# A change to a kernel

A Trainium2 kernel in raw Bass. Each change is traced through the code before it is run; then its result is given, and at the end why.

## The inputs

The reference program's inputs, by name, type and shape:

~~~text
x: float32 [32, 128, 128]
ctx_1024: float32 [32, 128, 128]
mask_Bx1xSxS2_ff0: float32 [32, 1, 128, 128]
mask_Bx1xSxS2_ik1: int32 [32, 1, 128, 128]
L0_xattn_wo_w: float32 [128, 128]
L0_xattn_wo_b: float32 [128]
L0_ffn_Wr: float32 [128, 8]
L0_ffn_br: float32 [8]
L0_ffn_W1: float32 [8, 128, 512]
L0_ffn_b1: float32 [8, 512]
L0_ffn_W2: float32 [8, 512, 128]
L0_ffn_b2: float32 [8, 128]
L1_xattn_wq: float32 [128, 128]
L1_xattn_wk: float32 [128, 128]
L1_xattn_wv: float32 [128, 128]
L1_xattn_wo: float32 [128, 128]
L1_xattn_bq: float32 [128]
L1_xattn_bk: float32 [128]
L1_xattn_bv: float32 [128]
L1_xattn_bo: float32 [128]
L1_ffn_clip_x: float32 [1]
L1_ffn_clip_down: float32 [1]
L1_ffn_w_gate: float32 [352, 128]
L1_ffn_w_up: float32 [352, 128]
L1_ffn_w_down: float32 [128, 352]
L2_xattn_Wq: float32 [128, 128]
L2_xattn_bq: float32 [128]
L2_xattn_Wk: float32 [128, 128]
L2_xattn_bk: float32 [128]
L2_xattn_Wv: float32 [128, 128]
L2_xattn_bv: float32 [128]
L2_xattn_Wo: float32 [128, 128]
L2_xattn_bo: float32 [128]
L2_ffn_slot_init: float32 [64, 128]
L2_ffn_slot_scale: float32 [64, 1]
L2_ffn_w1: float32 [64, 256]
L2_ffn_b1: float32 [64]
L2_ffn_w2: float32 [64, 64]
L2_ffn_b2: float32 [64]
L2_ffn_gru_wih: float32 [384, 128]
L2_ffn_gru_whh: float32 [384, 128]
L2_ffn_gru_bih: float32 [384]
L2_ffn_gru_bhh: float32 [384]
L2_ffn_wv: float32 [128, 128]
L2_ffn_bv: float32 [128]
L2_ffn_wo: float32 [128, 128]
L2_ffn_bo: float32 [128]
L2_ffn_tau: float32 [1]
L3_xattn_Wq: float32 [128, 1024]
L3_xattn_Wkv: float32 [128, 2048]
L3_xattn_Wout: float32 [1024, 128]
L3_xattn_bout: float32 [128]
L3_ffn_sw1: float32 [128, 256]
L3_ffn_sw2: float32 [128, 256]
L3_ffn_sw3: float32 [256, 128]
L3_ffn_ew1: float32 [8, 128, 256]
L3_ffn_ew2: float32 [8, 128, 256]
L3_ffn_ew3: float32 [8, 256, 128]
L3_ffn_rw: float32 [128, 8]
L3_ffn_rb: float32 [8]
~~~

## The kernel

This version passes the check below. Parts that the changes do not touch are left out, as marked.

~~~python
from contextlib import ExitStack
import concourse.bass as bass
import numpy as np
from concourse import mybir
F32 = mybir.dt.float32
BF16 = mybir.dt.bfloat16
F16 = mybir.dt.float16
I32 = mybir.dt.int32
ALU = mybir.AluOpType
ACT = mybir.ActivationFunctionType
AX = mybir.AxisListType.X
RMAX = bass.bass_isa.ReduceOp.max
P = 128
B, S, D = 32, 128, 128
G = 4
NG = B // G
T = G * S
H = 16
DH = D // H
DH3 = 64
IC3 = H * DH3 // P
BLK = 8
NU = G * H // BLK
E0, HID0 = 8, 512
C0 = HID0 // P
E3, HID3 = 8, 256
C3 = HID3 // P
# ... lines 28 to 52 left out
NT = 2 * T // P + E0 - 1
NQ = (NT + 3) // 4
PB = 2 * G
# ... lines 56 to 58 left out
NWS = 4
# ... lines 60 to 68 left out
WT3 = 3 * HID3
NW3 = 4
SHARED = 4 * IC3 * D
# ... lines 72 to 77 left out
def build(nc, x_d, ctx_d, ctxT_d, mask0_d, mask1_d, w_d, r_d, rank_d, we0_d, we3_d, big3_d, wg_d, wu_d, wd_d, out_d):
    with ExitStack() as stack:
# ... lines 80 to 85 left out
        big = sb("big", [P, max(BIG0, BIG3)])
# ... lines 87 to 96 left out
        half = sb("half", [P, G])
# ... lines 98 to 108 left out
        yTm = sb("yTm", [P, T])
# ... lines 110 to 137 left out
        gates = sb("gates", [P, PB, E0])
        gs = sb("gs", [P, 4 * G])
        ps = stack.enter_context(nc.psum_tensor("ps", [P, 8, 512], F32))
# ... lines 141 to 148 left out
        def tiles(k, n=D):
            return ps[:, k, 0:G * n].rearrange("p (b n) -> p b n", b=G)
# ... lines 151 to 174 left out
        shared3 = big[:, SHARED:SLOTS3].rearrange("p (w c m) -> p w c m", w=3, c=C3)
        ws3 = big[:, SLOTS3:XS3].rearrange("p (s n) -> p s n", s=NW3)
        w3 = ws3[:, :, :].rearrange("p s (w c m) -> p s w c m", w=3, c=C3)
# ... lines 178 to 182 left out
        out_stored = sem("out_stored")
# ... lines 184 to 200 left out
        loaded = [isem(f"loaded_{n}") for n in range(2)]
# ... lines 202 to 224 left out
        experts = Stream("experts", None, expert_y, yTm)
# ... lines 226 to 247 left out
        weights_loaded = [isem(f"weights_loaded_{n}") for n in range(NWS)]
        moe = {name: isem(f"moe_{name}") for name in
               ["sel", "rank", "index", "tiles", "scattered", "gathered", "sorted_loaded", "xT_psum", "xT", "turned_back",
                "stored", "first_added", "b2_added", "logits", "logit_row", "shifted", "gate_exp", "gates", "gateT_psum", "gateT", "hid_psum",
                "hid_act", "hid_dve", "expert", "combined", "b2_psum", "silu", "gated"]}
# ... lines 253 to 288 left out
        def router_dve(v, link, bias, sel, bank=7, n=1):
            v.wait_ge(moe["logits"], n)
            v.tensor_tensor(lg[:, :, :], tiles(bank, E0), row_bcast(bias, G), ALU.add).then_inc(moe["logit_row"], 1)
# ... lines 292 to 330 left out
        def quad(q, tiles=NT):
# ... lines 332 to 372 left out
            v.tensor_scalar(sort.tile_e, n_before, float(E0 - 1), None, ALU.min).then_inc(moe["tiles"], 1)
# ... lines 374 to 379 left out
        with nc.Block() as block:
# ... lines 381 to 405 left out
            def _(v):
# ... lines 407 to 413 left out
                for t in range(7):
                    m, n = (P, FF1) if t == 6 else (CH1[t % 3][1], D)
                    src = hT[0:m, t, 0:n]
                    scale = usc[0:m, t - 3:t - 2] if 3 <= t < 6 else (gsc[0:m, t:t + 1] if t < 3 else sc[0:m, 0:1])
# ... lines 418 to 478 left out
        assert [s.num for s in counted] == list(range(first, last + 1))
# ... lines 480 to 539 left out
        def x_group(g):
            return x_all[:, bass.ds(g * G, G), :]
        front.y, late.y, last_ln.y = front_y, y, y
        with nc.Block() as block:
# ... lines 544 to 566 left out
                        sp.wait_ge(moe["tiles"], g + 1)
# ... lines 568 to 911 left out
            def _(v):
# ... lines 913 to 936 left out
                def combine(g):
                    x = x_group(g)
                    v.wait_ge(moe["gathered"], 16 * 2 * G * (g + 1))
                    v.wait_ge(moe["b2_added"], g + 1)
                    for b in range(G):
                        m = v.scalar_tensor_tensor(x[:, b, :], yg0[:, b, :], sort0[g // 2].gab[:, g % 2 * G + b:g % 2 * G + b + 1], x[:, b, :], ALU.mult,
                                                   ALU.add)
                    m.then_inc(moe["first_added"], 1)
                    v.wait_ge(moe["first_added"], g + 1)
                    for b in range(G):
                        m = v.scalar_tensor_tensor(x[:, b, :], yg0[:, G + b, :],
                                                   sort0[g // 2].gab[:, PB + g % 2 * G + b:PB + g % 2 * G + b + 1],
                                                   x[:, b, :], ALU.mult, ALU.add)
                    m.then_inc(moe["combined"], 1)
                    v.wait_ge(moe["combined"], g + 1)
# ... lines 952 to 1025 left out
                        v.tensor_tensor(x_group(g), tiles(6), x_group(g), ALU.add).then_inc(moe["b2_added"], 1)
# ... lines 1027 to 1083 left out
        with nc.Block() as block:
# ... lines 1085 to 1129 left out
            def _(a):
# ... lines 1131 to 1150 left out
                for j in range(NG):
# ... lines 1152 to 1155 left out
                    for c, (at, m) in enumerate(CH1):
                        if c == NC1 - 1 and j + 1 < NG:
                            turned(j + 1)
                        a.wait_ge(moe["hid_psum"], j * NC1 + c + 1)
                        if j:
                            a.wait_ge(moe["hid_dve"], (j - 1) * NC1 + c + 1)
                        a.activation(hT[0:m, c, :], ps[0:m, c, :], ACT.Silu, scale=gsc[0:m, c:c + 1])\
                            .then_inc(moe["silu"], 1)
                a.activation(sc[:, 14:15], sc[:, 6:7], ACT.Exp)
            @block.vector
            def _(v):
                link = linker(v, steps)
                def spread_max(n, parts):
                    link(v.tensor_reduce(sc[:, 8:9], parts, AX, ALU.max))
                    v.tensor_scalar(spread, ones[:, :], sc[:, 8:9], None, ALU.mult).then_inc(max_spread, 1)
# ... lines 1171 to 1182 left out
                v.tensor_scalar(usc[:, :], usc[:, :], sc[:, 10:11], None, ALU.mult).then_inc(scales, 1)
                v.wait_ge(scales, 2)
                clipped(0)
                for j, g in enumerate(FF_ORDER):
                    if j + 1 < NG:
                        clipped(j + 1)
                    for c, (at, m) in enumerate(CH1):
                        v.wait_ge(moe["silu"], j * NC1 + c + 1)
                        v.scalar_tensor_tensor(h_all[0:m, g * NC1 + c, :], ps[0:m, 3 + c, :], usc[0:m, c:c + 1],
                                               hT[0:m, c, :], ALU.mult, ALU.mult).then_inc(moe["hid_dve"], 1)
                    for c, (at, m) in enumerate(CH1):
                        v.wait_ge(moe["hid_dve"], j * NC1 + c + 1)
# ... lines 1195 to 1200 left out
        FILL = 3
        L2_AT = [[NU * g + u if g < FILL else NU * FILL + 2 * NU * (g - FILL) + 2 * u for u in range(NU)] for g in range(NG)]
        L3_AT = [[L2_AT[FILL][0] + 1 + 2 * IC3 * g + 2 * c for c in range(IC3)] for g in range(NG)]
# ... lines 1204 to 1207 left out
        units = sorted([(L2_AT[g][u], 2, g, u) for g in range(NG) for u in range(NU)] +
# ... lines 1209 to 1211 left out
        TAIL = units[-1][0] + 5
        QK_AT, V_AT, OUT_AT = {}, {}, {}
        for g in range(NG):
            for c, at in enumerate(L3_AT[g]):
                QK_AT[at - 3] = (g, c)
                V_AT[at - 2] = (g, c)
                if c % 2:
                    OUT_AT[at + (4 if (g, c) != (NG - 1, IC3 - 1) else 3)] = (g, c)
        def find(times, hs):
            for g, at in enumerate(times):
                if at == hs:
                    return g
            return None
        def pro_at(hs, offset):
            return find([at[0] + offset for at in L2_AT], hs)
        def slot_at(hs, offset):
# ... lines 1228 to 1233 stand in the diff
        WINDOW = 16
        TABLE = [(0, 0, "hidden", 0), (0, 2, "hidden", 1), (1, 1, "hidden", 2), (2, 0, "hidden", 3), (2, 2, "turn", 0),
                 (3, 0, "hidden", 4), (4, 0, "hidden", 5), (4, 2, "hidden", 6), (5, 1, "hidden", 7), (5, 2, "turn", 1),
                 (6, 0, "hidden", 8), (7, 0, "hidden", 9), (7, 2, "hidden", 10), (8, 1, "hidden", 11), (8, 2, "turn", 2),
                 (9, 0, "hidden", 12), (10, 0, "hidden", 13), (11, 0, "hidden", 14), (12, 0, "hidden", 15),
                 (12, 2, "turn", 3), (13, 0, "hidden", 16), (14, 0, "hidden", 17), (15, 0, "hidden", 18)]
# ... lines 1240 to 1259 stand in the diff
                pe_items.setdefault((hs, place), []).append((g, kind, i))
                act_items.setdefault((hs, 2 if place == 2 else 1), []).append((g, kind, i))
                if kind == "hidden":
                    dve_items.setdefault((hs + 1, 1) if place == 2 else (hs, 2), []).append((g, kind, i))
                    out = (hs + 1, 2 if place == 2 else 1)
                    pe_items.setdefault(out, []).insert(0, (g, "output", i))
                    if ends_quad(i) and i >= NSH:
                        act_items.setdefault((hs + 1, 2), []).append((g, "back", quad_of(i) - 1))
                    if i == NSH - 1:
# ... lines 1269 to 1275 stand in the diff
        MOE_FROM = tiles_from[0]
        alternating = [n for n, unit in enumerate(units) if unit[0] < MOE_FROM]
        def score_bank(n):
            return BANK_X if n in alternating and n % 2 else 0
# ... lines 1280 to 1283 left out
        x_last = {BANK_X: (att_b["exps"], 2 * x_before_moe), 0: (att_b["exps"], 2 * len(units)), 1: (att_b["exps"], 2 * len(units)), BANK_T: (att_b["p_lo"], len(units))}
        z_last = {BANK_Z: (att_b["exps"], 2 * x_before_moe), BANK_A: (att_b["k3_col"], NG * IC3)}
        uses = 0
        for hs, place, item in order:
            g, kind, i = item
            if kind in ("turn", "hidden"):
                bank = TAIL_BANKS[uses % len(TAIL_BANKS)] if hs >= TAIL else BANK_X
# ... lines 1291 to 1293 left out
            elif i == 0 or (i >= NSH and (i - NSH) % 4 == 0):
                q = quad_of(i)
                bank = BANK_A if hs >= TAIL and (NQ + 1) * g + q & 1 else BANK_Z
# ... lines 1297 to 1304 left out
        def slot512(n, count=1):
            return h_all[:, n:n + count, :].rearrange("p a t -> p (a t)")
# ... lines 1307 to 1331 left out
        hnT = slot512(10)[:, 0:256]
        aT = slot512(10)[:, 256:512].rearrange("p (q t) -> p q t", q=2)
        sval = ou[:, :].rearrange("p (q n) -> p q n", q=2)
        yT3 = [slot512(11), slot512(12)]
        q3 = [slot512(13), slot512(14)]
        k3 = [slot512(15), slot512(16)]
        v3 = [slot512(17), slot512(18)]
        oT3 = [slot512(19), slot512(20), slot512(21)]
        expert_y = by_batch(slot512(22))
        ys3 = [by_batch(slot512(23)), big[:, YS1:YS1 + T].rearrange("p (t d) -> p t d", t=4)]
        hid = [hT[:, k // 2, 256 * (k % 2):256 * (k % 2) + 256] for k in range(4)]
        u3 = [hT[:, 2, 0:256], hT[:, 2, 256:512]]
# ... lines 1344 to 1349 stand in the diff
        n2 = dict(att_b)
        with nc.Block() as block:
            @block.sync
# ... lines 1353 to 1363 stand in the diff
                for hs in range(FIRST, LAST + 1):
                    g = pro_at(hs, -12)
                    if g:
                        sp.wait_ge(quantised, 6 * g)
                        sp.dma_start(hbuf[:, 0:NC1 - 1, :], h_d[g][:, 0:NC1 - 1, :]).then_inc(h_loaded, 16)
# ... lines 1369 to 1376 left out
                    if g is not None:
                        if g >= 2:
                            sp.wait_ge(n2["v_row"], IC3 * (g - 1))
                            sp.wait_ge(n2["k3_col"], IC3 * (g - 1))
                        sp.dma_start(ctx3[g % 2], ctxT_d[:, g * T:(g + 1) * T]).then_inc(loaded[g % 2], 16)
                    g = moe_at(hs, 6)
# ... lines 1383 to 1388 stand in the diff
                        if g:
                            sp.wait_ge(moe["xT_psum"], NQ * g)
# ... lines 1391 to 1397 stand in the diff
                                first, end = quad(q)
                                if g >= NP:
                                    sp.wait_ge(moe["gathered"], 16 * 2 * G * (g - NP + 1))
                                sp.wait_ge(moe["turned_back"], NQ * g + q + 1)
                                sp.dma_start(ys_d[g % NP].rearrange("(t p) d -> p t d", p=P)[:, first:end, :],
                                             ys3[q % 2][:, 0:end - first, :]).then_inc(moe["stored"], 16)
                    g = find([at + 6 for at in GATHER_AT], hs)
                    if g is not None:
# ... lines 1406 to 1412 stand in the diff
                def bank_a(reader):
                    if read_a:
                        pe.wait_ge(*read_a[-1])
                    read_a.append(reader)
                def bank_b(reader):
# ... lines 1418 to 1420 left out
                def turn_y(f, n):
                    pe.wait_ge(f.y_ready, n)
                    bank_b((f.yT_ready, n))
# ... lines 1424 to 1426 left out
                def tile(g, kind, i):
# ... lines 1428 to 1430 left out
                    bank = x_bank.get((g, kind, i))
                    if x_before.get((g, kind, i)):
                        pe.wait_ge(*x_before[(g, kind, i)])
                    if kind == "turn":
                        first, end = quad(i)
                        pe.wait_ge(moe["sorted_loaded"], 16 * (g + 1))
# ... lines 1437 to 1439 left out
                    if kind == "hidden":
                        if t < 0:
                            pe.wait_ge(experts.yT_ready, g + 1)
                            weights, rows_T = shared3, yTm[:, i * P:(i + 1) * P]
                        else:
                            pe.wait_ge(moe["xT"], NQ * g + t // 4 + 1)
                            pe.wait_ge(weights_loaded[sw % NW3], 16 * (sw // NW3 + 1))
# ... lines 1447 to 1451 left out
                        m.then_inc(moe["hid_psum"], 1)
                    if kind == "output":
                        pe.wait_ge(moe["hid_dve"], k + 1)
# ... lines 1455 to 1462 left out
                        m.then_inc(moe["expert"], 1)
                def work(place, hs):
                    chunk = QK_AT.get(hs)
                    if chunk and place == 0:
                        g, c = chunk
                        if c == 0:
                            pe.wait_ge(late.yT_ready, g + 1)
# ... lines 1470 to 1472 left out
                    if chunk and place == 2:
                        g, c = chunk
                        if c == 0:
                            pe.wait_ge(loaded[g % 2], 16 * (g // 2 + 1))
# ... lines 1477 to 1480 left out
                    if chunk and place == 0:
                        g, c = chunk
                        pe.wait_ge(n2["o_read"], number[(3, g, c)] + 1)
# ... lines 1484 to 1535 left out
                    if g is not None and place == 0:
                        pe.wait_ge(mid.yT_ready, g + 1)
                        bank_b((slot["hid"], g + 1))
                        pe.matmul(ps[0:HR, BANK_B, :], W("w1x"), yT_s, start=True, stop=True).then_inc(slot["hid_psum"], 1)
# ... lines 1540 to 1611 left out
                    if g is not None and place == 2:
                        turn_y(experts, g + 1)
                    g = moe_at(hs, 2)
                    if g is not None and place == 0:
                        pe.wait_ge(experts.yT_ready, g + 1)
# ... lines 1617 to 1623 stand in the diff
                    if g is not None and place == 0:
                        pe.wait_ge(front.yT_ready, g + 1)
                        bank_b((n2["q2_col"], g + 1))
                        pe.matmul(ps[:, BANK_B, :], W("wq2"), yT[:, :], start=True, stop=True).then_inc(n2["q2_psum"], 1)
                    for item in tile_items(place, hs):
                        tile(*item)
                def values(hs):
                    p = unit_at.get(hs - 2)
                    if p is not None:
                        _, layer, g, t = units[p]
                        if p:
                            pe.wait_ge(n2["o_read"], p)
# ... lines 1636 to 1646 left out
                        else:
                            pe.wait_ge(n2["v_row"], IC3 * g + t + 1)
# ... lines 1649 to 1655 left out
                def scores(n):
                    _, layer, g, t = units[n]
                    bank = score_bank(n)
                    if score_bank_free(n):
                        pe.wait_ge(n2["exps"], 2 * score_bank_free(n))
                    if layer == 2:
# ... lines 1662 to 1666 left out
                        for k in range(BLK):
                            i, a = divmod(k, 2)
                            at = 32 * (2 * c + a)
                            m = pe.matmul(ps[:, bank + a, i * S:(i + 1) * S], qm[at:at + 32, i, b * S:(b + 1) * S],
                                          keys[g % 2][at:at + 32, b * S:(b + 1) * S], start=True, stop=True)
                    else:
                        pe.wait_ge(n2["q_col"], IC3 * g + t + 1)
                        pe.wait_ge(n2["k3_col"], IC3 * g + t + 1)
                        for b in range(G):
                            for a in range(2):
                                m = pe.matmul(ps[:, bank + a, b * S:(b + 1) * S],
# ... lines 1678 to 1683 stand in the diff
                        scores(n)
                    work(0, hs)
                    p = unit_at.get(hs - 1)
                    for half in range(2):
                        if p is not None:
                            if half:
# ... lines 1690 to 1692 left out
                            pe.wait_ge(n2["p_normed"], 2 * p + 1 + half)
                            for k in range(4):
                                m = pe.transpose(ps[:, BANK_T, k * S:(k + 1) * S],
                                                 pb[:, p % 2, (4 * half + k) * S:(4 * half + k + 1) * S], ident)
                            m.then_inc(n2["transposed"], 1)
                        if half == 0:
                            values(hs)
                            work(1, hs)
# ... lines 1701 to 1706 stand in the diff
                    bank = x_bank.get((g, kind, i))
                    if kind == "turn":
                        first, end = quad(i)
                        a.wait_ge(moe["xT_psum"], NQ * g + i + 1)
                        if NQ * g + i >= 3:
                            last = min(NT, 4 * (i - 3) + 4) if i >= 3 else None
                            a.wait_ge(moe["hid_psum"], NTILE * g + NSH + last if last is not None
                                      else NTILE * (g - 1) + NSH + min(NT, 4 * (i - 3 + NQ) + 4))
                        a.activation(xsT3[i % 3][:, 0:(end - first) * P], ps[:, bank, 0:(end - first) * P], ACT.Copy)\
                            .then_inc(moe["xT"], 1)
                    if kind == "hidden":
                        k = NTILE * g + i
                        a.wait_ge(moe["hid_psum"], k + 1)
                        if k >= 2:
                            a.wait_ge(moe["hid_dve"], k - 1)
                        a.activation(u3[k % 2], ps[:, bank, 0:2 * P], ACT.Tanh, scale=0.5).then_inc(moe["silu"], 1)
                    if kind == "back":
                        first, end = quad(i)
                        n = NQ * g + i
                        a.wait_ge(moe["expert"], NTILE * g + NSH + end)
                        if n >= 2:
                            a.wait_ge(moe["stored"], 16 * (n - 1))
                        a.activation(ys3[i % 2][:, 0:end - first, :].rearrange("p t d -> p (t d)"),
                                     ps[:, z_bank[(g, i + 1)], 0:(end - first) * D], ACT.Copy).then_inc(moe["turned_back"], 1)
                def copy_yT(f, n, out):
                    a.wait_ge(f.yT_psum, n)
                    a.activation(out, ps[:, BANK_B, :], ACT.Copy).then_inc(f.yT_ready, 1)
                def work(place, hs):
# ... lines 1735 to 1738 left out
                    if g is not None and place == 2:
                        a.wait_ge(slot["hid_psum"], g + 1)
                        if g:
                            a.wait_ge(slot["new"], g)
                        a.activation(gT, ps[0:HR, BANK_B, :], ACT.Gelu, bias=c1[0:HR, :]).then_inc(slot["hid"], 1)
                    chunk = QK_AT.get(hs)
                    if chunk and place == 1:
                        g, c = chunk
                        a.wait_ge(n2["q_psum"], IC3 * g + c + 1)
# ... lines 1748 to 1750 left out
                        a.activation(q3[c % 2], ps[:, BANK_A, :], ACT.Copy, scale=DH3 ** -0.5).then_inc(n2["q_col"], 1)
                    chunk = V_AT.get(hs)
                    if chunk and place == 2:
                        g, c = chunk
                        a.wait_ge(n2["v_psum"], IC3 * g + c + 1)
# ... lines 1756 to 1758 left out
                        a.activation(v3[c % 2], ps[:, BANK_A, :], ACT.Copy).then_inc(n2["v_row"], 1)
# ... lines 1760 to 1765 left out
                    if g is not None and place == 1:
# ... lines 1767 to 1769 left out
                        a.activation(qT[:, :], ps[:, BANK_B, :], ACT.Identity, bias=W("bq2")).then_inc(n2["q2_col"], 1)
                    if g and place == 2:
# ... lines 1772 to 1774 left out
                        a.activation(keys[g % 2], ps[:, BANK_B, :], ACT.Identity, bias=W("bk2")).then_inc(n2["k_col"], 1)
# ... lines 1776 to 1785 left out
                    if g is not None and place == 2:
                        a.wait_ge(slot["in_psum"], g + 1)
                        a.activation(si_aT, ps[:, BANK_B, :], ACT.Copy).then_inc(slot["in_ready"], 1)
# ... lines 1789 to 1793 left out
                    if g is not None and place == 1:
                        a.wait_ge(slot["n_in"], g + 1)
                        a.activation(xn, xn, ACT.Tanh).then_inc(slot["n"], 1)
                    g = slot_at(hs, 7)
                    if g is not None and place == 1:
                        a.wait_ge(slot["newT_psum"], g + 1)
                        a.activation(hnT, ps[:, BANK_B, 0:256], ACT.Copy).then_inc(slot["newT"], 1)
                    g = slot_at(hs, 8)
                    if g is not None and place in (1, 2):
                        half = place - 1
                        a.wait_ge(slot["oT_psum"], 2 * g + half + 1)
# ... lines 1805 to 1808 left out
                    if g is not None and place == 2:
                        if g >= 2:
                            a.wait_ge(n2["q_psum"], IC3 * (g - 1))
                        copy_yT(late, g + 1, yT3[g % 2])
                    g = moe_at(hs, 1)
                    if g is not None and place == 2:
                        if g:
                            a.wait_ge(moe["hid_psum"], NTILE * (g - 1) + NSH)
# ... lines 1817 to 1823 left out
                for hs in range(FIRST, LAST + 1):
                    n, p = unit_at.get(hs), unit_at.get(hs - 1)
                    for half in range(2):
# ... lines 1827 to 1836 left out
                        if half == 0:
                            if p is not None:
# ... lines 1839 to 1841 left out
                                a.activation(pt[:, p % 2, 0:4 * S], ps[:, BANK_T, :], ACT.Copy).then_inc(n2["p_hi"], 1)
                            work(1, hs)
                    p = unit_at.get(hs - 2)
                    if p is not None:
                        _, layer, g, t = units[p]
                        a.wait_ge(n2["pv"], p + 1)
                        if layer == 2:
# ... lines 1849 to 1851 left out
                            a.activation(ous[t % 4], ps[:, BANK_PV, 0:2 * S], ACT.Copy).then_inc(n2["o_read"], 1)
                        else:
                            k = IC3 * g + t
                            if g and t < 3:
                                a.wait_ge(n2["out_psum"], IC3 // 2 * g)
                            elif t >= 3:
# ... lines 1858 to 1863 stand in the diff
                    layernorm_pool(g_, f, n)
                def add_bias(f, g, bias):
                    g_.wait_ge(f.y_ready, g + 1)
                    g_.tensor_tensor(x_group(g), x_group(g), row_bcast(bias, G), ALU.add).then_inc(n2["bias_" + bias], 1)
                def norm(n, half):
                    g_.wait_ge(n2["sums_turned"], 2 * n + half + 1)
                    p4 = pb[:, n % 2, 4 * half * S:4 * (half + 1) * S].rearrange("p (k s) -> p k s", k=4)
                    r4 = rcs[:, 8 * (n % 2) + 4 * half:8 * (n % 2) + 4 * half + 4]
                    g_.tensor_tensor(p4, p4, r4.unsqueeze(2).to_broadcast([P, 4, S]), ALU.mult).then_inc(n2["p_normed"], 1)
                for hs in range(FIRST, LAST + 1):
# ... lines 1874 to 1893 left out
                    g = slot_at(hs, 10)
                    if g is not None:
                        add_bias(late, g, "bout3")
                    g = moe_at(hs, 0)
                    if g is not None:
# ... lines 1899 to 1905 stand in the diff
                                    g_.wait_ge(moe["scattered"], 16 * 2 * G * g)
                                if g >= NP:
                                    g_.wait_ge(moe["sorted_loaded"], 16 * (g - NP + 1))
                            for e in (2 * k, 2 * k + 1):
                                g_.indirect_dma_start(xs_d[g % NP],
                                                      bass.IndirectOffsetOnAxis(ap=sort3[g].idx[:, e:e + 1], axis=0),
                                                      expert_y[:, e % G, :], None).then_inc(moe["scattered"], 16)
                        g = find([at + k for at in GATHER_AT], hs)
                        if g is not None:
                            if k == 0:
                                g_.wait_ge(moe["stored"], 16 * NQ * (g + 1))
                                if g:
                                    g_.wait_ge(moe["gathered"], 16 * 2 * G * g)
                                    g_.wait_ge(moe["combined"], g)
                            for e in (2 * k, 2 * k + 1):
# ... lines 1921 to 1928 stand in the diff
                slink = linker(v, steps)
                both = [P, 2, D]
                def stats(f, g):
                    f.x = x_group(g)
                    layernorm_stats_dve(v, f, g + 1, 0)
                def apply(f, g):
                    f.x = x_group(g)
                    layernorm_apply_dve(v, f, g + 1)
                def quantise(g, n):
                    block, kind = divmod(n, 3)
# ... lines 1939 to 1954 left out
                def tile(g, kind, i):
                    bank = x_bank.get((g, kind, i))
                    k = NTILE * g + i
                    if kind == "shared":
                        v.wait_ge(moe["expert"], NTILE * g + NSH)
                        v.tensor_tensor(x_group(g), tiles(z_bank[(g, 0)]), x_group(g), ALU.add).then_inc(moe["b2_added"], 1)
                    if kind == "hidden":
                        v.wait_ge(moe["silu"], k + 1)
                        v.scalar_tensor_tensor(u3[k % 2], u3[k % 2], 1.0, ps[:, bank, 0:2 * P], ALU.add, ALU.mult)\
                            .then_inc(moe["gated"], 1)
                        v.wait_ge(moe["gated"], k + 1)
                        if k >= 4:
                            v.wait_ge(moe["expert"], k - 3)
                        v.scalar_tensor_tensor(hid[k % 4], ps[:, bank, 2 * P:4 * P], 0.5, u3[k % 2], ALU.mult, ALU.mult)\
                            .then_inc(moe["hid_dve"], 1)
                def combine(g):
                    x = x_group(g)
                    v.wait_ge(moe["gathered"], 16 * 2 * G * (g + 1))
                    v.wait_ge(moe["b2_added"], g + 1)
                    for b in range(G):
                        m = v.scalar_tensor_tensor(x[:, b, :], yg3[:, b, :], sort3[g].gab[:, b:b + 1], x[:, b, :], ALU.mult,
                                                   ALU.add)
                    m.then_inc(moe["first_added"], 1)
                    v.wait_ge(moe["first_added"], g + 1)
                    for b in range(G):
                        m = v.scalar_tensor_tensor(x[:, b, :], yg3[:, G + b, :], sort3[g].gab[:, G + b:G + b + 1],
                                                   x[:, b, :], ALU.mult, ALU.add)
                    m.then_inc(moe["combined"], 1)
                def work(place, hs):
# ... lines 1984 to 1986 left out
                    if chunk and place == 2:
                        g, c = chunk
                        v.wait_ge(n2["k3_psum"], IC3 * g + c + 1)
# ... lines 1990 to 1992 left out
                        v.tensor_copy(k3[c % 2], ps[:, BANK_A, :]).then_inc(n2["k3_col"], 1)
                    chunk = OUT_AT.get(hs)
                    if chunk and place == 1:
# ... lines 1996 to 2000 left out
                        if k:
                            v.wait_ge(n2["chunk_added"], k)
                        v.tensor_tensor(x_group(g), tiles(BANK_A), x_group(g), ALU.add)\
                            .then_inc(n2["chunk_added"], 1)
                        if c == IC3 - 1:
                            v.wait_ge(n2["chunk_added"], k + 1)
# ... lines 2007 to 2082 left out
                    if g is not None and place == 1:
# ... lines 2084 to 2087 left out
                        v.tensor_tensor(alpha, alpha, srow[:, G:2 * G].unsqueeze(2).to_broadcast([P, G, SLOTS]),
                                        ALU.mult).then_inc(slot["alpha"], 1)
# ... lines 2090 to 2125 left out
                    if g is not None and place == 1:
                        v.wait_ge(slot["out_psum"], g + 1)
                        v.wait_ge(n2["bias_bos"], g + 1)
                        v.tensor_tensor(x_group(g), tiles(BANK_B), x_group(g), ALU.add).then_inc(slot["out_read"], 1)
# ... lines 2130 to 2136 left out
                    if g is not None and place == 1:
                        if g:
                            v.wait_ge(moe["scattered"], 16 * 2 * G * g)
                            v.wait_ge(experts.yT_psum, g)
                        apply(experts, g)
                    g = moe_at(hs, 2)
                    if g is not None and place == 1:
                        router_dve(v, link, "rb3", sel_z[:, G:PB, :], BANK_B, g + 1)
# ... lines 2145 to 2154 stand in the diff
                    v.wait_ge(n2["scores"], n + 1)
                    if n >= 2:
                        v.wait_ge(n2["exps"], 2 * (n - 1))
                    bank = score_bank(n)
                    v.tensor_reduce(nm[:, n % 2, :], ps[:, bank:bank + 2, :].rearrange("p a (j k) -> p (a j) k", k=S), AX,
                                    ALU.max, negate=True).then_inc(n2["maxed"], 1)
                def sums_inv(n, half):
                    at = 8 * (n % 2) + 4 * half
                    v.wait_ge(n2["exps"], 2 * n + half + 1)
                    if n >= 2:
                        v.wait_ge(n2["p_normed"], 2 * (n - 2) + half + 1)
                    v.reciprocal(rcs[:, at:at + 4], sums[:, at:at + 4]).then_inc(n2["sums_turned"], 1)
                for hs in range(FIRST, LAST + 1):
# ... lines 2168 to 2175 left out
                    if n is not None:
                        sums_inv(n, 0)
                    if p is not None:
                        v.wait_ge(n2["transposed"], 2 * p + 2)
                        if p >= 2:
# ... lines 2181 to 2186 stand in the diff
            def _(sp):
                sp.wait_ge(out_stored, 16 * NG)
def pack(parts, names, height):
    return np.concatenate([np.asarray(parts[name], np.float32).reshape(height, -1) for name, _ in names], axis=1)
# ... lines 2191 to 2255 left out
~~~

## The check

Each version is built for the chip and then run in the instruction-level simulator with its race detector on. The run must end, and the outputs must be finite and agree with the reference within bounds. A version can fail by a data race, a semaphore race, a deadlock, NaN or inf, wrong values, a read of memory that it has not written, or a refusal by the build. The simulator fills memory that was never written with NaN and refuses most reads of bytes that still belong to an earlier tile. The race detector takes semaphore waits and drains, with what follows from them, as order. Queue order serves between TensorE's matmuls and transposes, except in the row-tile case below; on another engine it does not order a compute instruction's write after an earlier compute instruction's read, whatever the distance. It also counts as data races, when nothing orders them, two engines on one PSUM bank and 32-partition quadrant, reads included; two matmuls from different row tiles of one tiling mode into one bank and quadrant; and two Pool instructions in which different Q7 cores both read or both write the same 16 partitions, the cores being counted from each operand's start partition. A wait on an engine's compute instruction covers its earlier compute instructions. Most reads of SBUF or PSUM bytes last written under another tensor's name are refused, padding included.

## Change 1, to the kernel above

~~~diff
--- before.py
+++ after.py
@@ -1228,6 +1228,7 @@
             return find([at + offset for at in SLOT_AT], hs)
         def moe_at(hs, offset):
             return find([at + offset for at in MOE_AT], hs)
+        NDW = E3 - NW3
         BANK_T, BANK_PV, BANK_A, BANK_B, BANK_X, BANK_Z = range(2, 8)
         NSH = G
         NTILE = NSH + NT
@@ -1240,20 +1241,26 @@
         TAIL_TABLE = [(i // 2, 2 * (i % 2), "hidden", i) for i in range(NTILE)]
         TAIL_TABLE += [((NSH + 4 * q) // 2 - 1, 2, "turn", q) for q in range(NQ)]
         TAIL_WINDOW = 10
+        ND = NG - 1
         tiles_from, window = [], []
-        for g in range(NG):
+        for g in range(ND):
             after = tiles_from[-1] + len(window[-1]) if g else 0
             start = max(MOE_AT[g] + 9, after)
             tiles_from.append(start)
             window.append(range(TAIL_WINDOW if start >= TAIL else WINDOW))
         GATHER_AT = [start + len(window[g]) + 2 for g, start in enumerate(tiles_from)]
         LAST = GATHER_AT[-1] + 6
+        DENSE_AT = tiles_from[-1] + len(window[-1]) + 1
+        COMBINE_AFTER = 6
+        DENSE_STEPS = [("hidden", h) for h in range(4)]
+        for e in range(E3 + 1):
+            DENSE_STEPS += [("output", e)] + [("hidden", h) for h in range(2 * e + 4, min(2 * e + 6, 2 * E3 + 2))]
         def ends_quad(i):
             return i in (NSH - 1, NTILE - 1) or (i >= NSH and (i - NSH) % 4 == 3)
         def quad_of(i):
             return 0 if i < NSH else 1 + (i - NSH) // 4
         pe_items, act_items, dve_items = {}, {}, {}
-        for g in range(NG):
+        for g in range(ND):
             in_tail = len(window[g]) == TAIL_WINDOW
             for at, place, kind, i in sorted(TAIL_TABLE if in_tail else TABLE, key=lambda row: row[:3]):
                 hs = tiles_from[g] + at
@@ -1269,7 +1276,7 @@
                         dve_items.setdefault((hs + 1, 2), []).append((g, "shared", 0))
         order = [(hs, place, item) for (hs, place) in sorted(pe_items) for item in pe_items[(hs, place)]]
         hidden_order = [item[0::2] for _, _, item in order if item[1] == "hidden"]
-        assert hidden_order == [(g, i) for g in range(NG) for i in range(NTILE)]
+        assert hidden_order == [(g, i) for g in range(ND) for i in range(NTILE)]
         assert [item[0::2] for _, _, item in order if item[1] == "output"] == hidden_order
         TAIL_BANKS = [BANK_X, 0, 1, BANK_T]
         x_bank, x_before, z_bank, z_before = {}, {}, {}, {}
@@ -1344,6 +1351,11 @@
         xsT3 = [hT[:, 3, :], hT[:, 4, :], hT[:, 5, :]]
         yg3 = hT[:, 6:8, :].rearrange("p a (b d) -> p (a b) d", d=D)
         wo2 = W("wo2p").rearrange("p (c i d) -> p c i d", c=2, i=2)
+        dense_w = [shared3] + [big[:, e * WT3:(e + 1) * WT3].rearrange("p (w c m) -> p w c m", w=3, c=C3) if e < NDW
+                               else w3[:, (NT * ND + e - NDW) % NW3] for e in range(E3)]
+        dense_u = [slot512(13), slot512(14)]
+        dense_h = [[slot512(15 + 2 * k + c) for c in range(C3)] for k in range(2)]
+        dense_banks = [(0, 1), (BANK_T, BANK_PV), (BANK_X, BANK_Z)]
         front.y, late.y, experts.y = y, y_s, expert_y
         mid.y = y_s
         mid.yT, late.yT = yT_s, None
@@ -1353,11 +1365,14 @@
             def _(sp):
                 def load_weights(k):
                     g, t = divmod(k, NT)
-                    if t == 0 or k < NW3:
+                    if g < ND and (t == 0 or k < NW3):
                         sp.wait_ge(moe["tiles"], g + 1)
                     if k >= NW3:
                         gb, tb = divmod(k - NW3, NT)
                         sp.wait_ge(moe["expert"], NTILE * gb + NSH + tb + 1)
+                    if g == ND:
+                        sp.dma_start(ws3[:, k % NW3, :], we3_d[NDW + t, :, :]).then_inc(weights_loaded[k % NW3], 16)
+                        return
                     e = sp.value_load(sort3[g].tile_e[:, t:t + 1], min_val=0, max_val=E0 - 1)
                     sp.dma_start(ws3[:, k % NW3, :], we3_d[bass.ds(e, 1), :, :].rearrange("e p n -> p (e n)"))\
                         .then_inc(weights_loaded[k % NW3], 16)
@@ -1383,6 +1398,10 @@
                     if g == 0:
                         for k in range(NW3):
                             load_weights(k)
+                    if hs == L3_AT[NG - 1][IC3 - 1]:
+                        sp.wait_ge(n2["v_psum"], IC3 * NG)
+                        sp.dma_start(big[:, 0:NDW * WT3].rearrange("p (e n) -> p e n", e=NDW),
+                                     we3_d[0:NDW, :, :].rearrange("e p n -> p e n")).then_inc(loaded[0], 16)
                     g = find([at + 1 for at in tiles_from], hs)
                     if g is not None:
                         sp.wait_ge(moe["scattered"], 16 * 2 * G * (g + 1))
@@ -1391,7 +1410,7 @@
                         sp.dma_start(xs3, xs_d[g % NP][0:NT * P, :].rearrange("(t p) d -> p t d", p=P)).then_inc(moe["sorted_loaded"], 16)
                     for place in range(3):
                         for g, kind, i in tile_items(place, hs):
-                            if kind == "output" and i >= NSH and NT * g + i - NSH + NW3 < NT * NG:
+                            if kind == "output" and i >= NSH and NT * g + i - NSH + NW3 < NT * ND + NW3:
                                 load_weights(NT * g + i - NSH + NW3)
                         for g, kind, q in evacuations(place, hs):
                             if kind == "back":
@@ -1406,7 +1425,10 @@
                         sp.wait_ge(moe["combined"], g + 1)
                         sp.dma_start(out_d.rearrange("b s d -> s b d")[:, g * G:(g + 1) * G, :], x_group(g))\
                             .then_inc(out_stored, 16)
-                sp.wait_ge(moe["stored"], 16 * NQ * NG)
+                sp.wait_ge(moe["b2_added"], ND + E3 + 1)
+                sp.dma_start(out_d.rearrange("b s d -> s b d")[:, (NG - 1) * G:NG * G, :], x_group(NG - 1))\
+                    .then_inc(out_stored, 16)
+                sp.wait_ge(moe["stored"], 16 * NQ * ND)
             @block.tensor
             def _(pe):
                 read_a, read_b = [], []
@@ -1617,7 +1639,7 @@
                         bank_b((moe["logit_row"], g + 1))
                         router_pe(pe, W("rw3"), BANK_B, yTm)
                     g = moe_at(hs, 4)
-                    if g is not None and place == 0:
+                    if g is not None and g < ND and place == 0:
                         bank_b((moe["index"], g + 1))
                         rank_pe(pe, sort3[g], sel_z[:, G:PB + 1, :], BANK_B, g + 1)
                     g = pro_at(hs, -2)
@@ -1678,6 +1700,38 @@
                                               q3[t % 2][64 * a:64 * a + 64, b * S:(b + 1) * S],
                                               k3[t % 2][64 * a:64 * a + 64, b * S:(b + 1) * S], start=True, stop=True)
                     m.then_inc(n2["scores"], 1)
+                def dense(kind, i):
+                    if kind == "hidden":
+                        e, c = divmod(i, 2)
+                        if i == 0:
+                            pe.wait_ge(experts.yT_ready, NG)
+                            pe.wait_ge(moe["hid_dve"], NTILE * ND)
+                            pe.wait_ge(n2["o_read"], len(units))
+                        if i == 2:
+                            pe.wait_ge(moe["turned_back"], NQ * ND)
+                        if i >= 3:
+                            pe.wait_ge(moe["hid_dve"], NTILE * ND + i - 2)
+                        if c == 0 and e == 1:
+                            pe.wait_ge(loaded[0], 16 * (NG // 2 + 1))
+                        if c == 0 and e > NDW:
+                            k = NT * ND + e - 1 - NDW
+                            pe.wait_ge(weights_loaded[k % NW3], 16 * (k // NW3 + 1))
+                        for half, bank in enumerate(dense_banks[i % 3]):
+                            m = pe.matmul(ps[:, bank, :], dense_w[e][:, half, c, :], yTm[:, :], start=True, stop=True)
+                        m.then_inc(moe["hid_psum"], 1)
+                    if kind == "output":
+                        pe.wait_ge(moe["hid_dve"], NTILE * ND + 2 * i + 2)
+                        if i == 0:
+                            pe.wait_ge(moe["logit_row"], NG)
+                            pe.wait_ge(n2["chunk_added"], IC3 // 2 * NG)
+                        if i >= 2:
+                            pe.wait_ge(moe["b2_added"], ND + i - 1)
+                        for b in range(G):
+                            for c in range(C3):
+                                m = pe.matmul(ps[:, (BANK_A, BANK_B)[i % 2], b * D:(b + 1) * D],
+                                              dense_h[i % 2][c][:, b * S:(b + 1) * S], dense_w[i][:, 2, c, :],
+                                              start=(c == 0), stop=(c == C3 - 1))
+                        m.then_inc(moe["expert"], 1)
                 for hs in range(FIRST, LAST + 1):
                     n, follows = unit_at.get(hs), unit_at.get(hs + 1)
                     if n is not None and n not in alternating:
@@ -1701,6 +1755,9 @@
                             if follows in alternating:
                                 scores(follows)
                     work(2, hs)
+                    if hs == DENSE_AT:
+                        for kind, i in DENSE_STEPS:
+                            dense(kind, i)
             @block.scalar
             def _(a):
                 def tile(g, kind, i):
@@ -1858,6 +1915,13 @@
                                 a.wait_ge(n2["out_psum"], IC3 // 2 * g + (t - 3) // 2 + 1)
                             a.activation(oT3[t % 3], ps[:, BANK_PV, :], ACT.Copy).then_inc(n2["o_read"], 1)
                     work(2, hs)
+                    if hs == DENSE_AT:
+                        for i in range(2 * E3 + 2):
+                            a.wait_ge(moe["hid_psum"], NTILE * ND + i + 1)
+                            if i >= 2:
+                                a.wait_ge(moe["hid_dve"], NTILE * ND + i - 1)
+                            a.activation(dense_u[i % 2], ps[:, dense_banks[i % 3][0], :], ACT.Tanh, scale=0.5)\
+                                .then_inc(moe["silu"], 1)
             @block.gpsimd
             def _(g_):
                 def pow_(f, n):
@@ -1899,7 +1963,7 @@
                         pow_(experts, g + 1)
                     for k in range(G):
                         g = moe_at(hs, 5 + k)
-                        if g is not None:
+                        if g is not None and g < ND:
                             if k == 0:
                                 g_.wait_ge(moe["index"], g + 1)
                                 if g:
@@ -1921,8 +1985,8 @@
                                 g_.indirect_dma_start(yg3[:, e, :], None, ys_d[g % NP],
                                                       bass.IndirectOffsetOnAxis(ap=sort3[g].idx[:, e:e + 1], axis=0))\
                                     .then_inc(moe["gathered"], 16)
-                g_.wait_ge(moe["gathered"], 16 * 2 * G * NG)
-                g_.wait_ge(moe["scattered"], 16 * 2 * G * NG)
+                g_.wait_ge(moe["gathered"], 16 * 2 * G * ND)
+                g_.wait_ge(moe["scattered"], 16 * 2 * G * ND)
             @block.vector
             def _(v):
                 link = linker(v, router_steps)
@@ -2145,10 +2209,35 @@
                     g = moe_at(hs, 4)
                     if g is not None and place == 1:
                         router_gates_dve(v, link, sel_z[:, G:PB, :], gates[:, 0:G, :], g + 1)
+                    if g is not None and g < ND and place == 1:
                         rank_dve(v, link, sort3[g], sel_z[:, G:PB, :], gates[:, 0:G, :], BANK_B, g + 1)
                     g = find([at + 5 for at in GATHER_AT], hs)
-                    if g is not None and place == 2:
+                    if g is not None and g < ND - 1 and place == 2:
                         combine(g)
+                def dense(kind, i):
+                    x = x_group(NG - 1)
+                    if kind == "hidden":
+                        e, c = divmod(i, 2)
+                        gate_bank, up_bank = dense_banks[i % 3]
+                        v.wait_ge(moe["silu"], NTILE * ND + i + 1)
+                        v.scalar_tensor_tensor(dense_u[i % 2], dense_u[i % 2], 1.0, ps[:, gate_bank, :], ALU.add, ALU.mult)\
+                            .then_inc(moe["gated"], 1)
+                        v.wait_ge(moe["gated"], NTILE * ND + i + 1)
+                        if e >= 2:
+                            v.wait_ge(moe["expert"], NTILE * ND + e - 1)
+                        v.scalar_tensor_tensor(dense_h[e % 2][c], ps[:, up_bank, :], 0.5, dense_u[i % 2], ALU.mult, ALU.mult)\
+                            .then_inc(moe["hid_dve"], 1)
+                    if kind == "output":
+                        bank = (BANK_A, BANK_B)[i % 2]
+                        v.wait_ge(moe["expert"], NTILE * ND + i + 1)
+                        if i:
+                            v.wait_ge(moe["b2_added"], ND + i)
+                            for b in range(G):
+                                m = v.scalar_tensor_tensor(x[:, b, :], ps[:, bank, b * D:(b + 1) * D],
+                                                           gates[:, b, i - 1:i], x[:, b, :], ALU.mult, ALU.add)
+                        else:
+                            m = v.tensor_tensor(x, tiles(bank), x, ALU.add)
+                        m.then_inc(moe["b2_added"], 1)
                 def hs_rows():
                     return hs_c[:, :].unsqueeze(1).to_broadcast(both)
                 def maxima(n):
@@ -2181,6 +2270,11 @@
                             v.wait_ge(n2["pv"], p - 1)
                         v.tensor_copy(pt[:, p % 2, 4 * S:8 * S], ps[:, BANK_T, :]).then_inc(n2["p_lo"], 1)
                     work(2, hs)
+                    if hs == DENSE_AT:
+                        for kind, i in DENSE_STEPS:
+                            dense(kind, i)
+                            if (kind, i) == ("output", COMBINE_AFTER):
+                                combine(ND - 1)
         next_iteration()
         with nc.Block() as block:
             @block.sync
~~~

### Trace

1. Hunks in order.
- `NDW = E3 - NW3` = 4.
- `ND` = 7; tile windows only for g < 7; new `DENSE_AT`, `DENSE_STEPS`, `COMBINE_AFTER`.
- Item tables and the assert run to `ND`.
- Views: `dense_w` (`shared3`, `big[0:3072]`, `w3`), `dense_u` (`h_all` slots 13, 14), `dense_h` (15 to 18), `dense_banks` (0,1), (2,3), (6,7).
- `load_weights`: static loads for g = 7 on `weights_loaded`.
- SP: DMA into `big[:, 0:3072]` on `loaded[0]`; load bound 109; last output DMA behind `b2_added`; `stored` to `ND`.
- PE: no `rank_pe` for g = 7; `dense` added.
- ACT: 18 Tanh activations.
- Pool: no scatter for g = 7; final waits to `ND`.
- DVE: no `rank_dve` for g = 7; `dense` added; `combine(6)` moved.

2. Constants: NT = 15, NQ = 4, NTILE = 19, NTILE·ND = 133, NT·ND = 105, WT3 = 768, C3 = 2, SHARED = 4096. No allocation is added. `DENSE_STEPS` runs h0 to h3, o0, h4, h5, o1, on to o6, h16, h17, o7, o8: 18 hidden, 9 output, matching ACT's `range(18)`.

3. Does `DENSE_AT` follow everything it waits for on the same queue? With s = `tiles_from[6]`, the last hidden is at s+15, its output and "back" at s+16, `DENSE_AT` = s+17, `LAST` = s+24. `L3_AT[7][7]` = 151, `TAIL` = 156. `MOE_AT` is left out. Since s ≥ `MOE_AT[6]` + 9, a spacing of 16 like `L3_AT`'s gives `DENSE_AT` ≥ `MOE_AT[7]` + 10, or + 4 with the short window. Group 7's gates at offset 4 are issued in `work`, before `dense`, in both cases.

4. Static loads. k = 105 to 108 give t = 0 to 3 and load experts 4 to 7 into slots 1, 2, 3, 0. For k = 105 SP waits for `expert` ≥ 114+4+11+1 = 130, the output of k = 101, the slot's last reader; k = 108 waits for 133. PE at e = 5 computes k = 105 and waits for 16·27; slot 1 has loads 1, 5, …, 105, which is 27. At e = 8, k = 108, slot 0, 28 loads, 16·28. `dense_w[5]` is slot 105 % 4 = 1, expert 4. The indices agree.

5. The DMA into `big[0:3072]` stays below `SHARED`. Can it overwrite weights still being read? It waits for `v_psum` ≥ 64, the V matmul at hs 149; the last Q and K matmuls at hs 148 are earlier PE instructions and are covered. 3072 is three of the four IC3·D blocks; which block the out-projection reads is left out. `loaded[0]` stands at 64 after g = 0, 2, 4, 6. PE's wait for 64 precedes that V matmul, so the new increments cannot meet it. PE waits for 16·5 = 80 at i = 2, the first read of `dense_w[1]`.

6. First use of the hidden banks. Before i = 0 PE waits for `hid_dve` ≥ 133, which covers DVE's reads of banks 0, 1, 2, 6 and, through `silu`, ACT's Tanh reads. ACT's "turn" copies were waited for through `xT`. `o_read` ≥ `len(units)` covers ACT's exps, `p_hi` and bank 3. At i = 2, `turned_back` ≥ 28 frees bank 7 and the "back" reads of bank 4.

7. Rotation. i = 3 reuses (0,1) and waits for `hid_dve` ≥ 134, the up read of h0, which follows the gate read. i = 9 waits for 140 (h6); i = 17 for 148 (h14). ACT reads the gate bank after `hid_psum`, DVE after `silu`, so no two engines meet on a bank. ACT at i = 2 waits for 134 before rewriting `dense_u[0]`.

8. Slots 13 to 18 were `q3`, `k3`, `v3`, all views of `h_all`. Their readers are PE matmuls before h0; ACT's wait for `hid_psum` ≥ 134 covers them, and DVE inherits it through `silu`. `dense_h[e % 2]` at e = 2 waits for `expert` ≥ 134 (o0), at e = 8 for 140 (o6). Each view is written whole before its first read.

9. Output banks 4 and 5. o0 waits for `hid_dve` ≥ 135, `chunk_added` ≥ 32 (four odd chunks in eight groups) and `logit_row` ≥ 8, the last printed reader of bank 5. o2 waits for `b2_added` ≥ 8: seven "shared" adds plus o0. o8 waits for 14, which is o6. The Trainium skill, "PSUM — Partial Sum Buffer", says a start matmul clears the bank's written-bits and not its data; each b finishes both c before the next start, so no partial sum is lost.

10. Operands. Hidden: [128,128] weights against `yTm` [128,512] fill one bank. Output: `dense_h` [hidden, tokens] against `dense_w[i][:, 2, c, :]` gives [tokens, D]. The meaning of w = 0, 1, 2 is in lines left out. Each DVE instruction has one PSUM tensor input and all operands start at partition 0.

11. With `rank_dve` gone for g = 7, is the read of `gates[:, b, i-1:i]` ordered after its write on DVE? The Trainium skill, "VectorE: DVE Perf Modes", warns that a per-partition scalar can be read stale without a semaphore. o1 waits for `b2_added` ≥ 8, an increment by o0, which is later on DVE than `router_gates_dve`; that wait covers the write. The same waits chain the adds into `x`. o0 follows `apply(experts, 7)` through `expert`, `yT_ready` and `logit_row`. Whether `gates` is zero for unselected experts is left out; the function receives `sel_z`.

12. Removed waits. The dropped `bank_b((index, 8))` has no later user. `apply(experts, 7)` waits for `scattered` ≥ 896, given by seven groups. No printed line waits for `index`, `tiles` or `gathered` of group 7.

13. Can `combine(6)` block for ever? It needs `gathered` ≥ 896. Pool's gather needs `stored` ≥ 448 and `combined` ≥ 6. The last store needs `turned_back` ≥ 28, issued by ACT at s+16, ahead of its dense loop. `combine(5)` sits at `tiles_from[5]` + 23 ≤ s+7. It touches `hT` and group 6, which `dense` leaves alone. No cycle forms.

14. End. SP waits for `combined` ≥ 7, then `b2_added` ≥ 7+9 = 16, which is o8, and stores group 7. Eight output DMAs give `out_stored` = 128. The new increments on `weights_loaded` and `loaded[0]` are all waited for before `next_iteration()`.

15. Weighing. Every printed count and order closes. The riskiest new access is the DMA over `big[:, 0:NDW * WT3]`, closed by `sp.wait_ge(n2["v_psum"], IC3 * NG)`; next is the `gates` read, closed by `v.wait_ge(moe["b2_added"], ND + i)`. What remains open lies in unprinted lines: the weight order in `big`, the masking of `gates`, and `MOE_AT`. The version should pass.

Verdict before the run: it passes the check (chance of passing: 80 in 100).

### Result

The version passed the check. It also gave the right result on a Trainium2 chip.

## Why change 1 passed

A near version failed with a semaphore race:

~~~text
SemaphoreRace: PE (I-24503) waits for semaphore $207 moe_sorted_loaded >= 112, which can be met by SP (I-16731) (incremented it to 112) and also by SP (I-16733) (incremented it to 128): on hardware the wait may pass after either.
~~~

From that version to this one:

~~~diff
--- before.py
+++ after.py
@@ -1402,5 +1402,5 @@
                         sp.wait_ge(n2["v_psum"], IC3 * NG)
                         sp.dma_start(big[:, 0:NDW * WT3].rearrange("p (e n) -> p e n", e=NDW),
-                                     we3_d[0:NDW, :, :].rearrange("e p n -> p e n")).then_inc(moe["sorted_loaded"], 16)
+                                     we3_d[0:NDW, :, :].rearrange("e p n -> p e n")).then_inc(loaded[0], 16)
                     g = find([at + 1 for at in tiles_from], hs)
                     if g is not None:
@@ -1713,5 +1713,5 @@
                             pe.wait_ge(moe["hid_dve"], NTILE * ND + i - 2)
                         if c == 0 and e == 1:
-                            pe.wait_ge(moe["sorted_loaded"], 16 * ND + 16)
+                            pe.wait_ge(loaded[0], 16 * (NG // 2 + 1))
                         if c == 0 and e > NDW:
                             k = NT * ND + e - 1 - NDW
~~~

The weakest place is the new DMA into `big[:, 0:NDW * WT3]`, which needs a completion semaphore on which each increment that a wait does not count is ordered after that wait or after the increments it counts.

The Trainium skill, "DMA: Bandwidth & Descriptors", states the rule: a DMA raises its semaphore in parts as each engine finishes. With two DMAs in flight on one semaphore, a wait can therefore pass on a mix of both, before the wanted one has landed.

The near version counted the weight load on `moe["sorted_loaded"]`. The "turn" wait `pe.wait_ge(moe["sorted_loaded"], 16 * (g + 1))` is 112 for g = 6, the value in the message. The two SP increments, I-16731 to 112 and I-16733 to 128, are two instruction numbers apart and bring in the last two of eight transfers, which points to the weight load and group 6's `xs3` load; the message does not say which is which. No printed wait puts the completion of one before the issue of the other, so PE could transpose `xs3` before it has landed. That harm on a chip is not run. In this block before the change only the `xs3` loads counted there, each after the first behind `sp.wait_ge(moe["xT_psum"], NQ * g)`.

This version uses `.then_inc(loaded[0], 16)`. The `ctx3` loads for g = 0, 2, 4, 6 bring it to 64. PE waits for 64 before the V matmul that completes `sp.wait_ge(n2["v_psum"], IC3 * NG)`, so the new DMA alone takes it to the 80 of `16 * (NG // 2 + 1)`.

The trace in hindsight. The forecast was right. Step 5 decided it: `loaded[0]` at 64, PE's wait for 64 ahead of the last V matmul, then 80 at i = 2. Step 15 credits the `v_psum` wait with protecting the overwritten weights; it also keeps the new increments apart from the earlier wait.

Steps 3 (`MOE_AT` spacing, a guess), 5 (which block of `big` the out-projection reads), 10 (meaning of w = 0, 1, 2), 11 (masking of `gates`) and 12 (unprinted waits) rested on left-out lines. The pass with the race detector on settles the schedule and the overwrite for the check, and the right result on the chip supports the weight order and the masking.

To carry over. When a change adds a DMA that increments an existing semaphore, check for every wait on that semaphore that each increment it does not count is ordered after the wait or after the increments it counts.
